# A change to a kernel

A Trainium2 kernel in raw Bass. Each change is traced through the code before it is run; then its result is given, and at the end why.

## The inputs

From the reference program:

~~~python
kernel_name = 'mk_perceiver_d1_seqx_r4_138c11'
~~~

The reference program's inputs, by name, type and shape:

~~~text
x: float32 [32, 64, 256]
ctx_1024: float32 [32, 1601, 256]
L0_xattn_Wq: float32 [256, 256]
L0_xattn_bq: float32 [256]
L0_xattn_Wk: float32 [256, 256]
L0_xattn_bk: float32 [256]
L0_xattn_Wv: float32 [256, 256]
L0_xattn_bv: float32 [256]
L0_xattn_Wp: float32 [256, 256]
L0_xattn_bp: float32 [256]
L0_attn_attn_circuit_params: float32 [16, 16]
L0_attn_ffn_circuit_params: float32 [16]
L0_attn_w1: float32 [1024, 16]
L0_attn_b1: float32 [1024]
L0_attn_w2: float32 [256, 1024]
L0_attn_b2: float32 [256]
L0_attn_gamma1: float32 [256]
L0_attn_beta1: float32 [256]
L0_attn_gamma2: float32 [256]
L0_attn_beta2: float32 [256]
L0_ffn_sg: float32 [704, 256]
L0_ffn_su: float32 [704, 256]
L0_ffn_sd: float32 [256, 704]
L0_ffn_rg: float32 [7, 704, 256]
L0_ffn_ru: float32 [7, 704, 256]
L0_ffn_rd: float32 [7, 256, 704]
L0_ffn_wr: float32 [7, 256]
L0_ffn_rb: float32 [7]
~~~

## The kernel

This version passes the check below. Parts that the changes do not touch are left out, as marked.

~~~python
import numpy as np
from contextlib import ExitStack
import concourse.bass as bass
from concourse import mybir
F32 = mybir.dt.float32
F32R = mybir.dt.float32r
ALU = mybir.AluOpType
ACT = mybir.ActivationFunctionType
AX = mybir.AxisListType
P = 128
B, SQ, D = 32, 64, 256
SK = 1601
H, HD = 16, 16
# ... lines 14 to 16 left out
QK = 4
KT = 13
W = KT * 32
SKP = QK * W
TILES_A_STEP = 2
NT = B * SQ // P
NH = NC * B
KSTEPS = NC * QK
VSTEPS = -(-KT // TILES_A_STEP)
STEPS = KSTEPS + VSTEPS
# ... lines 27 to 38 stand in the diff
FF = 1024
FC = FF // P
E, EI = 7, 704
EC = -(-EI // P)
NEXP = E + 1
TOK = B * SQ
GT = 4
NG = NT // GT
BR = 256
# ... lines 48 to 52 left out
SLOTS = NBLK * BJ
PLACES = (1 + TOPK * NT) * P
ASIDE = 528
COMBINED_IN = {NALL - 3: range(0, 4), NALL - 2: range(4, 9), NALL - 1: range(9, NT)}
# ... lines 57 to 65 stand in the diff
        plan = [[(0, 4), (0, 5), (0, 6)], [(0, 7), (0, 8), (0, 9)], [(0, 10), (0, 11), (0, 12)], [(0, 13), (0, 14), (1, 0)]]
# ... lines 67 to 73 stand in the diff
        self.eng, self.sem, self.n = eng, sem, 0
    def __call__(self, ins):
        self.n += 1
        ins.then_inc(self.sem, 1)
# ... lines 78 to 80 left out
def attention_and_circuit(nc, ctxT, x, wq, bq, wk, bk, wv, bv, wp, rows, ident, marks, x1_scr, x1_mv, x1_by, x1_rs, x1_ex, w1, b1, w2, wr, rb, rows_scr,
                          wgu, wd, tri, counts):
    with ExitStack() as ctx:
        sb = lambda n, s, d=F32: ctx.enter_context(nc.sbuf_tensor(n, s, d))
        ps = lambda n, s: ctx.enter_context(nc.psum_tensor(n, s, F32))
        sem = lambda n: ctx.enter_context(nc.semaphore(n))
# ... lines 87 to 109 left out
        keys = sb("a_keys", [P, NC, QK * KG])
        v_even = sb("a_v0", [P, KT, D])
        q_all, q_own = sb("a_q", [P, NC, TOK]), sb("a_qown", [P, 2, NC, 2, SQ])
        probs = sb("a_probs", [P, RING, HALF, W])
        pT = sb("a_pT", [P, TURNED, HALF, W])
        v_odd = sb("a_v1", [P, KT, D])
        v_of = lambda n: v_odd if n % 2 else v_even
# ... lines 117 to 120 left out
        rows_in = pT[:].rearrange("p s j k -> p (s j k)")
# ... lines 122 to 125 left out
        bq_sb = sb("q_bq", [P, NC])
        bk_sb, bv_sb = sb("a_bk", [P, NC]), sb("a_bv", [P, NC])
        wp_sb = sb("a_wp", [P, NC, D])
        bp_sb = sb("a_bp", [P, D])
# ... lines 130 to 136 stand in the diff
        oT = sb("a_oT", [P, NC, P])
        x_t = sb("a_x", [P, D])
        x_stats = sb("a_xst", [P, 6])
        ps_s, ps_k0, ps_m, ps_o, ps_k1 = ps("a_pss", [P, HALF, 512]), ps("a_psk", [P, 512]), ps("a_psm", [P, 512]), ps("a_pso", [P, 512]), ps("a_psl", [P, 512])
# ... lines 141 to 150 left out
        kv_filled, kv_copied = sem("a_kvf"), sem("a_kvc")
        s_filled, max_ready, max_turned, max_reduced, max_spread, bias_ready = (
            sem("a_sf"), sem("a_mr"), sem("a_mt"), sem("a_mre"), sem("a_ms"), sem("a_br"))
        exp_done, extra_ready, sums_ready, sums_spread, turned = sem("a_ed"), sem("a_er"), sem("a_sur"), sem("a_sus"), sem("a_tu")
        o_filled, total_filled, inverse_ready, sums_filled, o_copied, o_scaled, o_ready = (
            sem("a_of"), sem("a_tf"), sem("a_iv"), sem("a_suf"), sem("a_oc"), sem("a_os"), sem("a_or"))
        bv_laid, bv_filled, bp_ready = sem("a_bvl"), sem("a_bvf"), sem("a_bpr")
        y_filled, x1_biased, x1_ready, x1_summed, x1_free = sem("a_yf"), sem("a_xb"), sem("a_x1r"), sem("a_x1s"), sem("a_x1f")
# ... lines 159 to 186 left out
        PE_ORDER = order(
            "weigh.0 project.0 turn_q.0 expand.0 expand.1 expand.2 expand.3 expand.4 expand.5 expand.6 expand.7 contract.0 turn_q.1 expand.8 "
# ... lines 189 to 195 left out
        tiles = lambda g: slice(GROUPS[g][0], sum(GROUPS[g]))
# ... lines 197 to 201 left out
        Q_FIRST = 2
# ... lines 203 to 210 left out
        def _(sp):
# ... lines 212 to 242 left out
            sp.wait_ge(kv_filled, STEPS * B)
# ... lines 244 to 248 left out
            sp.wait_ge(s_filled, HALF * HALF * NH)
# ... lines 250 to 252 left out
            sp.wait_ge(o_filled, 2 * B)
# ... lines 254 to 265 left out
        def _(pool):
            def ctx_high(n, k, src):
                nc.gpsimd.tensor_tensor(out=tick[:], in0=tick[:], in1=tick[:], op=ALU.mult).then_inc(ticked, 1)
                nc.gpsimd.tensor_copy(c_hi[:, n % 2, k], src).then_inc(ctx_hi_done, 1)
            def ctx_low(n, k, src):
                pool.wait_ge(ctx_hi_done, NC * (n - 1) + k + 1)
                for q in range(QK):
                    cols = slice(q * W, (q + 1) * W)
                    last = nc.gpsimd.tensor_tensor(out=c_lo[:, n % 2, k, cols], in0=src[:, cols], in1=c_hi[:, n % 2, k, cols].bitcast(F32), op=ALU.subtract)
                last.then_inc(ctx_split, 1)
            def own_queries(n):
                pool.wait_ge(q_ready_all, NC * (n // 8 + 1))
                if n > 1:
                    pool.wait_ge(s_filled, HALF * HALF * NC * (n - 1))
                for e in range(2):
                    nc.gpsimd.tensor_scalar(q_own[:, n % 2, :, e, :], q_all[:, :, n * SQ:(n + 1) * SQ], mark[:, e:e + 1], None, ALU.mult).then_inc(q_owned, 1)
            def less_extra(h, i):
# ... lines 283 to 289 left out
                nc.gpsimd.tensor_scalar(extra[:], probs[:, at % RING, :, KG - 1], mark[:, EXTRA], None, ALU.mult).then_inc(extra_ready, 1)
                pool.wait_ge(extra_ready, at + 1)
                nc.gpsimd.tensor_tensor(out=sums[:, h % 2, :, 2 * e + r], in0=esum[:, h % 2, :, 2 * e + r], in1=extra[:], op=ALU.subtract).then_inc(sums_ready, 1)
            def spread_sums(h):
# ... lines 294 to 296 left out
                nc.gpsimd.tensor_tensor(out=sums_in[:].rearrange("p j q b -> p (j q) b"),
                                        in0=inverse[:].unsqueeze(2).to_broadcast([32, 4 * HALF, 32]),
                                        in1=mark[0:32, DIAG].unsqueeze(1).to_broadcast([32, 4 * HALF, 32]), op=ALU.mult).then_inc(sums_spread, 1)
            def gather(h):
                n, m = h // 2, h % 2
                b = n % 2
                pool.wait_ge(o_copied, h + 1)
                nc.gpsimd.tensor_tensor(out=o_part[:, h % 2, 0:P], in0=o_part[:, h % 2, 0:P], in1=o_part[:, h % 2, P:2 * P], op=ALU.mult).then_inc(o_scaled, 1)
# ... lines 305 to 328 left out
            def period(h):
# ... lines 330 to 335 left out
                if n + 2 < B:
                    if k == 0:
                        pool.wait_ge(kv_filled, STEPS * (n + 1))
# ... lines 339 to 352 left out
            def angles_by(n, span):
                pool.wait_ge(x1_summed, 2 * span.stop)
                nc.gpsimd.tensor_scalar(x1_by[:, 1, span], x1_mv[:, span, 0], -1.0 / (2.0 * np.pi), None, ALU.mult).then_inc(by_set, 1)
# ... lines 356 to 360 left out
                nc.gpsimd.tensor_scalar(x1_by[:, 0, span], x1_rs[:, span], 1.0 / (2.0 * np.pi), None, ALU.mult).then_inc(by_set, 1)
                nc.gpsimd.tensor_tensor(out=x1_by[:, 1, span], in0=x1_by[:, 1, span], in1=x1_rs[:, span], op=ALU.mult).then_inc(by_set, 1)
# ... lines 363 to 366 left out
            pool.wait_ge(kv_filled, STEPS * (B - 1))
# ... lines 368 to 370 left out
            angles_by(0, slice(0, NT - 2))
# ... lines 372 to 375 left out
            pool.wait_ge(kv_filled, STEPS * B)
# ... lines 377 to 389 left out
            for i in range(KNOWN_IN, NT - 2):
                last = nc.gpsimd.tensor_scalar(u[:, i, :], x1[:, i, :], x1_by[:, 0, i:i + 1], x1_by[:, 1, i:i + 1], ALU.mult, ALU.add)
# ... lines 392 to 394 left out
            pool.wait_ge(s_filled, HALF * HALF * NH)
            pool.wait_ge(o_filled, NC * (B - 1))
# ... lines 397 to 402 left out
            pool.wait_ge(turned, HALF * NH)
# ... lines 404 to 415 left out
            for stage, g in POOL_ORDER:
                if stage == "by":
                    angles_by(1, slice(NT - 2, NT))
                    continue
                n = int(stage[-1])
                pool.wait_ge(var_done[n], g + 1)
                nc.gpsimd.tensor_tensor(out=rstd[:, tiles(g)], in0=vare[:, tiles(g)], in1=expo[:, tiles(g)], op=ALU.pow).then_inc(rstd_done[n], 1)
        @block.scalar
        def _(act):
# ... lines 425 to 440 stand in the diff
                if h > 1:
                    act.wait_ge(o_ready, h - 1)
                nc.scalar.copy(o_part[:, h % 2, :], ps_o[:, 0:2 * P]).then_inc(o_copied, 1)
            def copy_steps(steps):
                for n, s in steps:
                    at = STEPS * n + s
                    act.wait_ge(kv_filled, at + 1)
                    kind, *of = order_of(n)[s]
                    if kind == "k":
                        m, q = of
                        if n > 0:
                            act.wait_ge(s_filled, HALF * HALF * (NC * (n - 1) + m + 1))
                        nc.scalar.activation(keys[:, m, q * KG:(q + 1) * KG], step_bank(at)[:, 0:KG], ACT.Identity, bias=bk_sb[:, m:m + 1]).then_inc(kv_copied, 1)
                    else:
                        t = of[0]
                        if n > 1:
                            act.wait_ge(o_filled, NC * (n - 1))
                        if t < KT - 1:
                            nc.scalar.copy(v_of(n)[:, t:t + 2, :], step_bank(at)[:].rearrange("p (t d) -> p t d", t=2)).then_inc(kv_copied, 1)
                        else:
                            nc.scalar.activation(v_of(n)[:, t, :], step_bank(at)[:, 0:D], ACT.Identity, scale=mark[:, KEPT]).then_inc(kv_copied, 1)
            def copy_rows(g):
                for k in range(NC):
                    i = NC * g + k
                    act.wait_ge(q_rows_filled, i + 1)
                    nc.scalar.copy(rowsT[:, k, tokens(g)], row_bank(i)).then_inc(q_rows_copied, 1)
            def queries(g):
                act.wait_ge(wq_loaded, 64)
                for m in range(NC):
                    i = NC * g + m
                    act.wait_ge(q_filled, i + 1)
                    nc.scalar.activation(q_all[:, m, tokens(g)], ps_s[:, i % 4, :], ACT.Identity, bias=bq_sb[:, m:m + 1]).then_inc(q_ready_all, 1)
            def angles(i):
# ... lines 474 to 476 left out
                if 2 * i + 1 >= KNOWN_IN:
                    act.wait_ge(kv_filled, STEPS * B)
                for t in range(2 * i, 2 * i + 2):
                    last = nc.scalar.activation(u[:, t, :], x1[:, t, :], ACT.Identity, bias=x1_by[:, 1, t:t + 1], scale=x1_by[:, 0, t:t + 1])
                last.then_inc(centred[0], 1)
            def first_high(k):
                act.wait_ge(first_loaded, 16)
                nc.scalar.copy(c_hi[:, 0, k], first_ctx[:, 0, k, :]).then_inc(ctx0_hi_done, 1)
            act.wait_ge(cleared, 1)
            nc.scalar.activation(esum[:, 0, 0, 0:1], rows_expo[:, 0:1], ACT.Exp).then_inc(cleared, 1)
            copy_rows(0)
            act.wait_ge(w_loaded, 32)
            nc.scalar.copy(w_hi[:], w_raw).then_inc(w_hi_done, 1)
# ... lines 490 to 497 left out
            queries(3)
            act.wait_ge(const_loaded, 16 * CONSTS)
            copy_steps([(0, s) for s in range(FIRST_STEPS)])
            FORMER, LATTER = range(HALF // 2), range(HALF // 2, HALF)
# ... lines 502 to 532 stand in the diff
                    copy_out(h - 1)
                if h + 1 < NH:
                    exponentials(h + 1, 0, LATTER)
                copy_steps(steps[3][1:])
            for h in range(-1, NH):
                period(h)
            act.wait_ge(expo_set, 1)
            act.wait_ge(kv_filled, STEPS * B)
            def centre(g, n, out, src):
# ... lines 542 to 544 left out
                cols = slice(HD if n == 1 and g < Q_FIRST else 0, D)
                for i in each(g):
                    last = nc.scalar.activation(out[:, i, cols], src[:, i, cols], ACT.Identity, bias=shift[:, i:i + 1], scale=rstd[:, i:i + 1])
                last.then_inc(centred[n], 1)
            for stage, g in ACT_ORDER:
# ... lines 550 to 554 left out
                elif stage == "centre_q":
                    act.wait_ge(scale_set[1], g + 1)
                    for i in each(g):
                        last = nc.scalar.activation(a[:, i, 0:HD], t[:, i, 0:HD], ACT.Identity, bias=shift[:, i:i + 1], scale=rstd[:, i:i + 1])
# ... lines 559 to 561 left out
                elif stage == "cos":
# ... lines 563 to 566 left out
                    nc.scalar.activation(by_head(heads, g)[:, :, 0], by_head(t, g)[:, :, 0], ACT.Sin, scale=-TWO_PI)
                    nc.scalar.activation(by_head(c, g)[:, :, 1:HD], by_head(t, g)[:, :, 1:HD], ACT.Sin, scale=-TWO_PI).then_inc(cosines, 1)
                elif stage == "centre1":
                    centre(g, 1, a, t)
                elif stage == "q_cos":
                    act.wait_ge(q_angle, g + 1)
                    act.wait_ge(zeroed, QC_ZERO)
                    nc.scalar.activation(q_heads[:, tiles(g), 0], qn[:, tiles(g), 0], ACT.Sin, scale=-TWO_PI)
                    nc.scalar.activation(qc[:, tiles(g), 1:HD], qn[:, tiles(g), 1:HD], ACT.Sin, scale=-TWO_PI).then_inc(q_cosines, 1)
                elif stage == "exp_table":
                    nc.scalar.activation(first_exp[:], x1_ex[:, 0:1], ACT.Exp)
                elif stage == "copy_q":
# ... lines 579 to 583 left out
                    nc.scalar.copy(qT[0:3 * HD, g % 2, 0:n * P], ps_q[:, 0:n * P]).then_inc(qt_copied, 1)
                elif stage == "relu":
                    i, j, g = g, g % FC, g // FC
                    n = GROUPS[g][1]
                    if j == 0 and g == 0:
                        act.wait_ge(o_filled, 2 * B)
# ... lines 590 to 594 left out
                    nc.scalar.activation(hT[:, g % 2, j, 0:n * P], ps_h[:, i % 2, 0:n * P], ACT.Relu, bias=b1_sb[:, j:j + 1]).then_inc(h_copied, 1)
# ... lines 596 to 599 left out
                elif stage == "copy_x":
                    act.wait_ge(xt_filled, g + 1)
                    if g > 3:
                        act.wait_ge(l_filled, g - 3)
                    nc.scalar.copy(xT[:, g % 4].rearrange("p k d -> p (k d)"), ps_x[:, g % 2, :]).then_inc(xt_copied, 1)
        @block.vector
# ... lines 606 to 629 stand in the diff
                dve.wait_ge(total_filled, h + 1)
                if h > 0:
                    dve.wait_ge(sums_spread, h)
                nc.vector.reciprocal(inverse[:], ps_s[0:32, 0, W:W + 4 * HALF]).then_inc(inverse_ready, 1)
            def residual(t):
                dve.wait_ge(x1_biased, t + 1)
                dve.wait_ge(y_filled, t + 1)
                nc.vector.tensor_tensor(x_t[:], ps_m[:, D:2 * D], x_t[:], ALU.add).then_inc(x1_ready, 1)
                dve.wait_ge(x1_ready, t + 1)
# ... lines 639 to 641 left out
            def row_sums(g):
# ... lines 643 to 649 left out
                span = slice(GT * g, GT * (g + 1))
                nc.vector.tensor_scalar(rows_vare[:, span], rows_mv[:, span, 1], EPS, None, ALU.add).then_inc(rows_var_done, 1)
            def normalise_rows(g):
                dve.wait_ge(pow_done, g + 1)
                for t in range(GT * g, GT * (g + 1)):
                    nc.vector.tensor_scalar(x_sb[:, t, :], x_sb[:, t, :], rows_mv[:, t, 0:1], rows_rstd[:, t:t + 1],
                                            ALU.subtract, ALU.mult).then_inc(norm_done, 1)
# ... lines 657 to 681 left out
            dve.wait_ge(const_loaded, 16 * CONSTS)
            for m in range(NC):
                nc.vector.tensor_copy(oT[:, m, :], bv_sb[:, m:m + 1].to_broadcast([P, P])).then_inc(bv_laid, 1)
            dve.wait_ge(bv_filled, 1)
# ... lines 686 to 709 stand in the diff
            affine_done = {}
            def v(ins):
                ch(ins)
                ch.wait()
# ... lines 714 to 721 left out
            def shift_of(g, n):
                dve.wait_ge(rstd_done[n], g + 1)
                nc.vector.scalar_tensor_tensor(out=shift[:, tiles(g)], in0=mv[:, tiles(g), 0], scalar=-1.0, in1=rstd[:, tiles(g)],
                                               op0=ALU.mult, op1=ALU.mult).then_inc(scale_set[n], 1)
            def many(z, g, width=D):
                return z.unsqueeze(1).to_broadcast([P, GROUPS[g][1], width])
            for stage, g in DVE_ORDER:
# ... lines 729 to 737 left out
                elif stage == "rows":
# ... lines 739 to 741 left out
                    ch(nc.vector.tensor_scalar(q_row[:, 0, :], row[:, G1, 0:HD], 1.0 / (2.0 * np.pi), None, ALU.mult))
                    ch(nc.vector.tensor_scalar(q_row[:, 1, :], row[:, B1, 0:HD], 1.0 / (2.0 * np.pi), 0.25, ALU.mult, ALU.add))
                    ch.wait()
                elif stage == "scan":
                    dve.wait_ge(cosines, g + 1)
                    v(nc.vector.tensor_tensor_scan(f(t), f(c), f(heads), 0.0, ALU.mult, ALU.add))
                elif stage == "residual":
                    v(nc.vector.scalar_tensor_tensor(out=f(t), in0=f(u), scalar=2.0 * np.pi, in1=f(t), op0=ALU.mult, op1=ALU.add))
# ... lines 750 to 752 left out
                elif stage == "q_angles":
# ... lines 754 to 758 left out
                    v(nc.vector.tensor_tensor(z(qx), a[:, tiles(g), 0:HD], many(q_row[:, 0, :], g, HD), ALU.mult))
# ... lines 760 to 762 left out
                elif stage == "affine":
                    dve.wait_ge(centred[1], g + 1)
                    v(nc.vector.tensor_tensor(t[:, tiles(g), :], a[:, tiles(g), :], many(row[:, G1, :], g), ALU.mult))
                    affine_done[g] = ch(nc.vector.tensor_tensor(t[:, tiles(g), :], t[:, tiles(g), :], many(ffn_row[:], g), ALU.add))
                elif stage == "circuit":
                    n = GROUPS[g][1]
                    dve.wait_ge(q_cosines, g + 1)
                    v(nc.vector.tensor_tensor_scan(f(qs), f(qc), f(q_heads), 0.0, ALU.mult, ALU.add))
# ... lines 771 to 780 left out
                elif stage == "second":
                    dve.wait_ge(centred[2], g + 1)
                    z = lambda y: y[:, tiles(g), :]
                    v(nc.vector.tensor_tensor(z(a), z(a), many(row[:, G2, :], g), ALU.mult))
# ... lines 785 to 792 left out
        def _(pe):
# ... lines 794 to 797 left out
            def step(n, s):
                at = STEPS * n + s
                if at > 1:
                    pe.wait_ge(kv_copied, at - 1)
                if s == 0 and n > 0:
                    pe.wait_ge(ctx_split, NC * n)
                bank, slot = step_bank(at), n % 2
                kind, *of = order_of(n)[s]
                if kind == "k":
                    m, q = of
                    for k in range(NC):
                        mm = three(bank[:, 0:W], [w[:, 0, k, m * P:(m + 1) * P] for w in (w_hi, w_lo)],
                                   [c[:, slot, k].rearrange("p (t g a) -> p g t a", g=QK, a=32)[:, q] for c in (c_hi, c_lo)], k == 0, k == NC - 1)
                else:
                    for t in range(of[0], min(of[0] + TILES_A_STEP, KT)):
                        for k in range(NC):
                            mm = three(bank[:, (t % 2) * D:(t % 2 + 1) * D], [c[:, slot, k, P * t:P * (t + 1)] for c in (c_hi, c_lo)], [w[:, 1, k, :] for w in (w_hi, w_lo)], k == 0, k == NC - 1)
                mm.then_inc(kv_filled, 1)
            def scores(h, i):
                n, m = h // 2, h % 2
                at = HALF * h + i
                e, r = quads(h)[i]
                if i == 0:
                    pe.wait_ge(q_owned, 2 * n + 2)
                    last_step = max(z for z, of in enumerate(order_of(n)) if of[0] == "k" and of[1] == m)
                    pe.wait_ge(kv_copied, STEPS * n + last_step + 1)
                if at == 0:
                    pe.wait_ge(q_ready_all, NC * NG)
                for j in range(HALF):
                    if at > 0:
                        pe.wait_ge(max_ready, HALF * (at - 1) + j + 1)
                    for g in range(QK):
# ... lines 830 to 867 stand in the diff
                pe.wait_ge(sums_spread, h + 1)
                for j in range(HALF):
                    for e in range(2):
                        mm = nc.tensor.matmul(ps_o[32 * j:32 * j + 32, P + SQ * e:P + SQ * (e + 1)], mark[0:32, PARITY[e]],
                                              sums_in[:, j, 2 * e:2 * e + 2].rearrange("p q b -> p (q b)"), start=True, stop=True)
# ... lines 873 to 879 stand in the diff
            def turn_rows(g):
                pe.wait_ge(norm_done, GT * (g + 1))
                for k in range(NC):
                    i = g * NC + k
                    if i >= 4:
                        pe.wait_ge(q_rows_copied, i - 3)
                    for j in range(GT):
                        mm = nc.tensor.transpose(row_bank(i)[:, j * P:(j + 1) * P], x_sb[:, GT * g + j, k * P:(k + 1) * P], a_id_sb[:])
                    mm.then_inc(q_rows_filled, 1)
            def project_in(g):
                pe.wait_ge(q_rows_copied, NC * (g + 1))
                for m in range(NC):
# ... lines 892 to 894 left out
                    for k in range(NC):
                        mm = nc.tensor.matmul(ps_s[:, i % 4, :], wq_sb[:, k, m * P:(m + 1) * P],
                                              rowsT[:, k, tokens(g)], start=(k == 0), stop=(k == NC - 1))
                    mm.then_inc(q_filled, 1)
# ... lines 899 to 906 left out
            project_in(3)
            pe.wait_ge(w_split, 1)
            pe.wait_ge(ctx0_split, NC)
            pe.wait_ge(cleared, 3)
            for s in range(FIRST_STEPS):
                step(0, s)
            scores(0, 0)
            pe.wait_ge(bv_laid, NC)
# ... lines 915 to 959 stand in the diff
                period(h)
            def idle_work(n):
                for _ in range(n):
                    nc.tensor.matmul(ps_f[:, 1, 0:D], id_sb[:], w2_sb[:, 0, :], start=True, stop=True)
# ... lines 964 to 970 stand in the diff
                elif stage == "project":
                    project_out(NT - 1)
                elif stage == "turn_q":
                    t0, n = GROUPS[g]
# ... lines 975 to 979 left out
                    for j in range(n):
                        mm = nc.tensor.transpose(ps_q[:, j * P:(j + 1) * P], qt[:, t0 + j].rearrange("p s d -> p (s d)").bitcast(F32), id_sb[:])
                    mm.then_inc(qt_filled, 1)
# ... lines 983 to 993 left out
                elif stage == "contract":
# ... lines 995 to 999 left out
                    for j in range(2):
                        n = 2 * g + j - GROUPS[at][0]
                        for m in range(FC):
                            mm = nc.tensor.matmul(ps_f[:, g % 2, j * D:(j + 1) * D], hT[:, at % 2, m, n * P:(n + 1) * P], w2_sb[:, m, :],
                                                  start=(m == 0), stop=(m == FC - 1))
                    mm.then_inc(f_filled, 1)
                elif stage == "turn_x":
# ... lines 1007 to 1012 left out
                    for j in range(2):
                        for k in range(NC):
                            mm = nc.tensor.transpose(ps_x[:, g % 2, (NC * j + k) * P:(NC * j + k + 1) * P], a[:, 2 * g + j, k * P:(k + 1) * P], id_sb[:])
                    mm.then_inc(xt_filled, 1)
                elif stage == "logits":
                    pe.wait_ge(xt_copied, g + 1)
                    for j in range(2):
                        i = 2 * g + j
                        for k in range(NC):
                            mm = nc.tensor.matmul(ps_l[:, i * E:(i + 1) * E], xT[:, g % 4, NC * j + k, :], wr_sb[:, k, :], start=(k == 0), stop=(k == NC - 1))
                    mm.then_inc(l_filled, 1)
    return x1, id_sb, gu_raw, d_raw, tri_sb, cnt_sb, lg
def experts(nc, out_stored, rows_scr, ys_scr, wgu, wd, acc, id_sb, gu_raw, d_raw, tri_sb, cnt_sb, lg, out):
    with ExitStack() as ctx:
        sb = lambda n, s, d=F32: ctx.enter_context(nc.sbuf_tensor(n, s, d))
        ps = lambda n, s: ctx.enter_context(nc.psum_tensor(n, s, F32))
        sem = lambda n: ctx.enter_context(nc.semaphore(n))
# ... lines 1030 to 1052 left out
        taken, ranks, going, again = (sb(f"e_{n}", [P, E, NT]) for n in ("tk", "rk", "go", "ag"))
# ... lines 1054 to 1074 left out
        HALVES = (slice(0, 3 * 2 * P), slice(3 * 2 * P, 2 * EI))
# ... lines 1076 to 1133 left out
        def _(pool):
            def split_d(w, s, nth):
# ... lines 1136 to 1139 left out
                nc.gpsimd.tensor_tensor(out=tick[:], in0=tick[:], in1=tick[:], op=ALU.mult).then_inc(ticked, 1)
# ... lines 1141 to 1160 left out
            nc.gpsimd.tensor_tensor(out=values[:, :, 0:SLOTS], in0=values[:, :, SLOTS:].bitcast(F32),
                                    in1=iota[:, 1:1 + KT2].unsqueeze(2).to_broadcast([P, KT2, SLOTS]), op=ALU.mult).then_inc(high_values, 1)
# ... lines 1163 to 1175 left out
        def _(dve):
# ... lines 1177 to 1184 left out
            def split_gu(w, s, z):
                dve.wait_ge(gu_hi_done, 2 * w + z + 1)
                cols = HALVES[z]
                nc.vector.tensor_tensor(gu_lo[:, s, :, cols], gu_raw[:, s, :, cols], gu_hi[:, s, :, cols].bitcast(F32),
                                        ALU.subtract).then_inc(gu_split, 1)
            def gate(b, s, c):
# ... lines 1191 to 1194 left out
                nc.vector.tensor_tensor(hidden(s, c), up, silu[0:P if c < EC - 1 else REST, c % 2, :], ALU.mult).then_inc(h_done, 1)
# ... lines 1196 to 1224 left out
            def route():
# ... lines 1226 to 1232 left out
                nc.vector.tensor_tensor(taken[:].rearrange("p e t -> p t e"), top[:, 0], top[:, 1], ALU.add).then_inc(taken_ready, 1)
# ... lines 1234 to 1340 left out
        def _(act):
            def split_rows(b, s):
                act.wait_ge(x_filled, b + 1)
                nc.scalar.copy(x_hi[:, s].rearrange("p k r -> p (k r)"), ps_x[:, s, :]).then_inc(x_hi_done, 1)
            def split_gu(w, s, z, nth):
                if z == 0 and nth > 0:
                    act.wait_ge(gu_loaded[s], 16 * nth)
                cols = HALVES[z]
                nc.scalar.copy(gu_hi[:, s, :, cols], gu_raw[:, s, :, cols]).then_inc(gu_hi_done, 1)
# ... lines 1350 to 1356 left out
            def split_h(b, s, c):
# ... lines 1358 to 1362 left out
                nc.scalar.copy(h_hi[r, s, c, :], hidden(s, c)).then_inc(h_hi_done, 1)
            split_gu(0, 1, 0, 0)
            act.wait_ge(exp_in, 1)
            nc.scalar.activation(pr[:], pr[:], ACT.Exp).then_inc(exp_done, 1)
# ... lines 1367 to 1369 left out
            def body(it):
                for s in range(2):
# ... lines 1372 to 1376 left out
                    if b == TABLE_BLOCK:
                        act.wait_ge(table_filled, 1)
                        nc.scalar.copy(table_b[:], ps_x[:, 1, SLOTS:2 * SLOTS]).then_inc(table_split, 1)
                    gate(b, s, 2)
                    split_h(b, s, 1)
                    if b == 1:
                        act.wait_ge(high_values, 1)
                        nc.scalar.activation(values[:, :, SLOTS:], values[:, :, SLOTS:].bitcast(F32), ACT.Identity, scale=lane).then_inc(value_ready, 1)
# ... lines 1385 to 1406 left out
        def _(pe):
# ... lines 1408 to 1411 left out
            def turn_rows(b, s):
# ... lines 1413 to 1420 left out
                for k in range(NC):
                    for j in range(BJ):
                        mm = nc.tensor.transpose(ps_x[:, s, k * BR + j * P:k * BR + (j + 1) * P], xb[:, s, j, k * P:(k + 1) * P], id_sb[:])
                mm.then_inc(x_filled, 1)
            def gate_up(b, s, c):
# ... lines 1426 to 1429 left out
                for half in range(2 if c < EC - 1 else 1):
                    cols = slice((2 * c + half) * P, (2 * c + half + 1) * P)
                    for k in range(NC):
                        mm = three(bank[:, half * BR:(half + 1) * BR], [z[:, w, k, cols] for z in (gu_hi, gu_lo)],
# ... lines 1434 to 1439 left out
            def down(b, s):
# ... lines 1441 to 1448 left out
                for j in range(BJ):
                    for c in range(EC):
# ... lines 1451 to 1455 left out
                        else:
                            nc.tensor.matmul(out, h_hi[:, s, c, rows], d_lo[:, w, c, :], start=False, stop=False)
                            mm = nc.tensor.matmul(out, h_hi[:, s, c, rows], d_hi[:, w, c, :], start=False, stop=True)
# ... lines 1459 to 1477 left out
            def rank_sums():
                pe.wait_ge(taken_ready, 1)
                for i, within in enumerate((tri_sb, one_sb)):
                    mm = nc.tensor.matmul(ps_y[:, 0, i * D:i * D + NT * E], within[:], taken[:].rearrange("p e t -> p (e t)"), start=True, stop=True)
                mm.then_inc(ranks_filled, 1)
            def fill_table():
                pe.wait_ge(low_hot_ready, 4)
                pe.wait_ge(value_ready, 1)
                for c in range(KT2):
                    mm = nc.tensor.matmul(ps_x[:, 1, 0:2 * SLOTS], low_hot[:, c, :], values[:, c, :], start=(c == 0), stop=(c == KT2 - 1))
# ... lines 1488 to 1515 left out
        cut = EI - EI % P
# ... lines 1517 to 1551 left out
~~~

## The check

Each version is built for the chip and then run in the instruction-level simulator with its race detector on. The run must end, and the outputs must be finite and agree with the reference within bounds. A version can fail by a data race, a semaphore race, a deadlock, NaN or inf, wrong values, a read of memory that it has not written, or a refusal by the build. The simulator fills memory that was never written with NaN and refuses most reads of bytes that still belong to an earlier tile.

## Change 1, to the kernel above

~~~diff
--- before.py
+++ after.py
@@ -27,12 +27,11 @@
 K = lambda m, q: ("k", m, q)
 V = lambda t: ("v", t)
 STEP_ORDER = [K(0, 0), K(0, 1), K(0, 2), K(0, 3), V(0), V(2), K(1, 0), V(4), K(1, 1), K(1, 2), K(1, 3), V(6), V(8), V(10), V(12)]
-FIRST_TILES = 8
 FIRST_ORDER = [K(0, 0), K(0, 1), K(0, 2), K(0, 3), K(1, 0), K(1, 1), V(0), K(1, 2), K(1, 3), V(2), V(4), V(6), V(8), V(10), V(12)]
 FIRST_STEPS = QK
 order_of = lambda n: STEP_ORDER if n else FIRST_ORDER
 HALF = PAIRS // NC
-RING, TURNED = 5, 6
+RING, TURNED = 6, 5
 OWN, DIAG, EXTRA, KEPT, PARITY = slice(0, 2), slice(2, 34), slice(34, 35), slice(35, 36), (slice(36, 68), slice(68, 100))
 SCALE = float(HD) ** 0.5
 EPS = 1e-5
@@ -57,9 +56,9 @@
 TWO_PI_PARTS = (6.28125, 2.0 * np.pi - 6.28125)
 ROUND = 12582912.0
 def quads(h):
-    return ((1, 0), (1, 1), (0, 0), (0, 1)) if h % 3 == 1 else ((0, 0), (0, 1), (1, 0), (1, 1))
+    return ((1, 1), (0, 0), (0, 1), (1, 0)) if h % 2 else ((0, 0), (0, 1), (1, 0), (1, 1))
 def turned_slot(h, i):
-    return (i, (4, 5, 0, 1)[i], 2 + i)[h % 3]
+    return 4 if h % 2 and i == 0 else i
 def steps_in(h):
     n = h // 2
     if h < 0:
@@ -67,7 +66,7 @@
     elif h % 2 == 0:
         plan = [[(n + 1, 1)], [(n + 1, 2), (n + 1, 3)], [(n + 1, 4), (n + 1, 5)], [(n + 1, 6), (n + 1, 7), (n + 1, 8)]]
     else:
-        plan = [[(n + 1, 9)], [(n + 1, 10), (n + 1, 11)], [(n + 1, 12), (n + 1, 13)], [(n + 1, 14), (n + 2, 0)]]
+        plan = [[], [(n + 1, 9), (n + 1, 10), (n + 1, 11)], [(n + 1, 12), (n + 1, 13)], [(n + 1, 14), (n + 2, 0)]]
     return [[z for z in quarter if z[0] < B] for quarter in plan]
 class Chain:
     def __init__(self, eng, sem):
@@ -130,7 +129,7 @@
         a_id_sb = sb("a_id", [P, P])
         mark = sb("a_marks", [P, 100])
         tick = sb("a_tick", [P, 1])
-        nmax, lowest, bias = sb("a_nmax", [P, 2, 2 * HALF]), sb("a_low", [2 * HALF, 2, 32]), sb("a_bias", [P, 4, 2 * HALF])
+        nmax, lowest, bias = sb("a_nmax", [P, 2, HALF * HALF]), sb("a_low", [HALF * HALF, 2, 32]), sb("a_bias", [P, 2, HALF * HALF])
         esum, extra, sums = sb("a_esum", [P, 2, HALF, 4]), sb("a_ex", [P, HALF]), sb("a_sums", [P, 2, HALF, 4])
         sums_in = sb("a_sin", [32, HALF, 4, 32])
         inverse, o_part = sb("a_inv", [32, HALF * 4]), sb("a_op", [P, 2, 4 * SQ])
@@ -425,16 +424,15 @@
             def exponentials(h, i, some=range(HALF)):
                 at = HALF * h + i
                 e, r = quads(h)[i]
-                group = 2 * h + i // 2
-                act.wait_ge(bias_ready, group + 1)
+                act.wait_ge(bias_ready, h + 1)
                 for j in some:
                     z = probs[:, at % RING, j, 0:KG]
-                    at_bias = HALF * (i % 2) + j
-                    nc.scalar.activation(z, z, ACT.Exp, bias=bias[:, group % 4, at_bias:at_bias + 1], scale=-1.0,
+                    at_bias = HALF * i + j
+                    nc.scalar.activation(z, z, ACT.Exp, bias=bias[:, h % 2, at_bias:at_bias + 1], scale=-1.0,
                                          accum_out=esum[:, h % 2, j, 2 * e + r:2 * e + r + 1]).then_inc(exp_done, 1)
-            def copy_bias(group):
-                act.wait_ge(max_spread, group + 1)
-                nc.scalar.copy(bias[:, group % 4, :], ps_m[:, P:P + 2 * HALF]).then_inc(bias_ready, 1)
+            def copy_bias(h):
+                act.wait_ge(max_spread, h + 1)
+                nc.scalar.copy(bias[:, h % 2, :], ps_m[:, P:P + HALF * HALF]).then_inc(bias_ready, 1)
             def copy_out(h):
                 act.wait_ge(o_filled, h + 1)
                 act.wait_ge(sums_filled, h + 1)
@@ -502,31 +500,22 @@
             def period(h):
                 steps = steps_in(h)
                 if h >= 0:
-                    exponentials(h, 1, FORMER)
-                    copy_bias(2 * h + 1)
-                    exponentials(h, 1, LATTER)
+                    exponentials(h, 1)
                 copy_steps(steps[0])
                 for i in ANGLES_IN.get((h, 1), ()):
                     angles(i)
                 if h >= 0:
-                    exponentials(h, 2, FORMER)
-                copy_steps(steps[1][:1])
+                    exponentials(h, 2)
                 for i in ANGLES_IN.get((h, 2), ()):
                     angles(i)
+                copy_steps(steps[1])
                 if h >= 0:
-                    exponentials(h, 2, LATTER)
-                copy_steps(steps[1][1:])
-                if h + 1 < NH:
-                    copy_bias(2 * h + 2)
-                if h >= 0:
-                    exponentials(h, 3, FORMER)
-                copy_steps(steps[2][:1])
-                if h >= 0:
-                    exponentials(h, 3, LATTER)
+                    exponentials(h, 3)
                 for i in ANGLES_IN.get((h, 3), ()):
                     angles(i)
-                copy_steps(steps[2][1:])
+                copy_steps(steps[2])
                 if h + 1 < NH:
+                    copy_bias(h + 1)
                     exponentials(h + 1, 0, FORMER)
                 copy_steps(steps[3][:1])
                 if h > 0:
@@ -606,24 +595,23 @@
         def _(dve):
             def take_scores(h, i):
                 at = HALF * h + i
-                group = 2 * h + i // 2
                 if at >= RING:
                     dve.wait_ge(sums_ready, at - RING + 1)
                     dve.wait_ge(turned, at - RING + 1)
                 elif at == 2:
                     dve.wait_ge(ctx_split, NC)
                 for j in range(HALF):
-                    at_max = HALF * (i % 2) + j
+                    at_max = HALF * i + j
                     dve.wait_ge(s_filled, HALF * at + j + 1)
                     nc.vector.tensor_scalar(probs[:, at % RING, j, 0:KG], ps_s[:, j, 0:KG], -SCALE, None,
-                                            ALU.mult, ALU.min, accum_out=nmax[:, group % 2, at_max:at_max + 1]).then_inc(max_ready, 1)
-            def reduce_max(group):
-                dve.wait_ge(max_turned, group + 1)
-                nc.vector.tensor_reduce(lowest[:, group % 2, :], ps_m[0:2 * HALF, 0:P].rearrange("u (g b) -> u b g", g=QK), AX.X, ALU.min).then_inc(max_reduced, 1)
+                                            ALU.mult, ALU.min, accum_out=nmax[:, h % 2, at_max:at_max + 1]).then_inc(max_ready, 1)
+            def reduce_max(h):
+                dve.wait_ge(max_turned, h + 1)
+                nc.vector.tensor_reduce(lowest[:, h % 2, :], ps_m[0:HALF * HALF, 0:P].rearrange("u (g b) -> u b g", g=QK), AX.X, ALU.min).then_inc(max_reduced, 1)
             def turn(h, i):
                 at = HALF * h + i
                 dve.wait_ge(exp_done, HALF * (at + 1))
-                if i >= 2 and h > 0:
+                if i == 1 and h > 0:
                     dve.wait_ge(o_filled, h)
                 nc.vector.transpose(pT[:, turned_slot(h, i)].rearrange("p j k -> p (j k)"), probs[:, at % RING].rearrange("p j k -> p (j k)")).then_inc(turned, 1)
             def invert(h):
@@ -686,24 +674,26 @@
             nc.vector.tensor_tensor(bp_sb[:], ps_o[:, D:2 * D], bp_sb[:], ALU.add).then_inc(bp_ready, 1)
             def period(h):
                 for i in range(HALF):
+                    taken = (h + 1, i + 1) if i < HALF - 1 else (h + 2, 0)
                     if i == 2 and h > 0:
                         if h + 1 < NH:
-                            dve.wait_ge(s_filled, HALF * (HALF * (h + 1) + i) + 1)
+                            dve.wait_ge(s_filled, HALF * (HALF * (h + 1) + 3) + 1)
                         invert(h - 1)
-                    if h + 1 < NH:
-                        take_scores(h + 1, i)
+                    if taken[0] < NH:
+                        take_scores(*taken)
                     if h >= 0:
                         turn(h, i)
-                    if i % 2 == 1 and h + 1 < NH:
-                        reduce_max(2 * (h + 1) + i // 2)
                     if i == 1 and h % 4 == 1 and h > 4:
                         residual(h // 4 - 1)
+                    if i == 2 and h + 1 < NH:
+                        reduce_max(h + 1)
                     if h == NH - 1:
                         for z in TURNS_IN[i]:
                             if z == 0:
                                 dve.wait_ge(s_filled, HALF * HALF * NH)
                             round_turns(z)
                             leave_turns(z)
+            take_scores(0, 0)
             for h in range(-1, NH):
                 period(h)
             ch = Chain(dve, dv)
@@ -830,38 +820,32 @@
                         mm = nc.tensor.matmul(ps_s[32 * g:32 * g + 32, j, 0:KG], q_own[32 * j:32 * j + 32, n % 2, m, e, 32 * r:32 * r + 32],
                                               keys[32 * j:32 * j + 32, m, g * KG:(g + 1) * KG], start=True, stop=True)
                     mm.then_inc(s_filled, 1)
-            def turn_max(group):
-                pe.wait_ge(max_ready, 2 * HALF * (group + 1))
-                if group > 0:
-                    pe.wait_ge(bias_ready, group)
-                nc.tensor.transpose(ps_m[0:2 * HALF, 0:P], nmax[:, group % 2, :], a_id_sb[:]).then_inc(max_turned, 1)
-            def spread_max(group):
-                pe.wait_ge(max_reduced, group + 1)
+            def turn_max(h):
+                pe.wait_ge(max_ready, HALF * HALF * (h + 1))
+                if h > 0:
+                    pe.wait_ge(bias_ready, h)
+                nc.tensor.transpose(ps_m[0:HALF * HALF, 0:P], nmax[:, h % 2, :], a_id_sb[:]).then_inc(max_turned, 1)
+            def spread_max(h):
+                pe.wait_ge(max_reduced, h + 1)
                 for g in range(QK):
-                    mm = nc.tensor.matmul(ps_m[32 * g:32 * g + 32, P:P + 2 * HALF], lowest[:, group % 2, :], a_id_sb[0:2 * HALF, 0:2 * HALF], start=True, stop=True)
+                    mm = nc.tensor.matmul(ps_m[32 * g:32 * g + 32, P:P + HALF * HALF], lowest[:, h % 2, :], a_id_sb[0:HALF * HALF, 0:HALF * HALF],
+                                          start=True, stop=True)
                 mm.then_inc(max_spread, 1)
-            def weigh(h, some):
+            def weigh(h):
                 n, m = h // 2, h % 2
-                if some.start == 0:
-                    pe.wait_ge(turned, HALF * (h + 1))
-                    pe.wait_ge(kv_copied, STEPS * (n + 1))
-                    if h > 0:
-                        pe.wait_ge(o_copied, h)
-                for t in some:
+                pe.wait_ge(turned, HALF * (h + 1))
+                pe.wait_ge(kv_copied, STEPS * (n + 1))
+                if h > 0:
+                    pe.wait_ge(o_copied, h)
+                for t in range(KT):
                     for j in range(HALF):
                         p = HALF * m + j
-                        cols = slice(32 * t, 32 * t + 32)
-                        if h % 3 == 1:
-                            moving = pT[:].rearrange("p (e r) j k -> p e r j k", r=2)[:, 0:3:2, :, j, cols]
-                        else:
-                            first = h % 3
-                            moving = pT[:, first:first + 4, j, cols]
-                        mm = nc.tensor.matmul(ps_o[32 * j:32 * j + 32, 0:P], v_of(n)[:, t, 32 * p:32 * p + 32], moving, start=(t == 0), stop=(t == KT - 1))
-                if some.stop == KT:
-                    mm.then_inc(o_filled, 1)
+                        mm = nc.tensor.matmul(ps_o[32 * j:32 * j + 32, 0:P], v_of(n)[:, t, 32 * p:32 * p + 32],
+                                              pT[:, h % 2:h % 2 + HALF, j, 32 * t:32 * t + 32], start=(t == 0), stop=(t == KT - 1))
+                mm.then_inc(o_filled, 1)
             def total(h):
                 pe.wait_ge(sums_ready, HALF * (h + 1))
-                pe.wait_ge(max_ready, min(HALF * (HALF * (h + 2) + 1) + 1, HALF * HALF * NH))
+                pe.wait_ge(max_ready, min(HALF * (HALF * (h + 2) + 2) + 1, HALF * HALF * NH))
                 nc.tensor.matmul(ps_s[0:32, 0, W:W + 4 * HALF], mark[:, DIAG], sums[:, h % 2].rearrange("p j q -> p (j q)"),
                                  start=True, stop=True).then_inc(total_filled, 1)
             def spread(h):
@@ -873,7 +857,7 @@
                 mm.then_inc(sums_filled, 1)
             def project_out(t):
                 pe.wait_ge(o_ready, 4 * t + 4)
-                pe.wait_ge(bias_ready, min(8 * t + 12, 2 * NH))
+                pe.wait_ge(bias_ready, min(4 * t + 6, NH))
                 for e in range(NC):
                     mm = nc.tensor.matmul(ps_m[:, D:2 * D], oT[:, e, :], wp_sb[:, e, :], start=(e == 0), stop=(e == NC - 1))
                 mm.then_inc(y_filled, 1)
@@ -915,45 +899,41 @@
             for m in range(NC):
                 mm = nc.tensor.matmul(ps_o[:, D:2 * D], oT[:, m, :], wp_sb[:, m, :], start=(m == 0), stop=(m == NC - 1))
             mm.then_inc(bv_filled, 1)
+            scores(0, 1)
             def period(h):
                 steps = steps_in(h)
                 if h + 1 < NH:
-                    scores(h + 1, 1)
-                if h >= 0:
-                    spread_max(2 * h + 1)
+                    scores(h + 1, 2)
+                if h > 0:
+                    weigh(h - 1)
                 for z in steps[0]:
                     step(*z)
                 if h > 0:
-                    weigh(h - 1, range(FIRST_TILES))
-                if h > 0:
                     total(h - 1)
                 if h + 1 < NH:
-                    scores(h + 1, 2)
-                for z in steps[1][:1]:
-                    step(*z)
+                    scores(h + 1, 3)
                 if h % 4 == 1 and h > 4:
                     project_out(h // 4 - 1)
-                if h + 1 < NH:
-                    turn_max(2 * h + 2)
-                for z in steps[1][1:]:
-                    step(*z)
-                if h > 0:
-                    weigh(h - 1, range(FIRST_TILES, KT))
-                if h + 1 < NH:
-                    scores(h + 1, 3)
-                    if h % 4 == 1 and h > 4:
-                        pe.wait_ge(x1_ready, h // 4)
-                    spread_max(2 * h + 2)
-                for z in steps[2]:
+                for z in steps[1]:
                     step(*z)
                 if h + 2 < NH:
                     scores(h + 2, 0)
+                if h + 1 < NH:
+                    if h % 4 == 1 and h > 4:
+                        pe.wait_ge(x1_ready, h // 4)
+                    turn_max(h + 1)
+                for z in steps[2][:1]:
+                    step(*z)
+                if h + 1 < NH:
+                    spread_max(h + 1)
+                for z in steps[2][1:]:
+                    step(*z)
+                if h + 2 < NH:
+                    scores(h + 2, 1)
                 for z in steps[3][:1]:
                     step(*z)
                 if h > 0:
                     spread(h - 1)
-                if h + 1 < NH:
-                    turn_max(2 * h + 3)
                 for z in steps[3][1:]:
                     step(*z)
             for h in range(-1, NH):
@@ -964,7 +944,7 @@
             for stage, g in PE_ORDER:
                 if stage == "weigh":
                     total(NH - 1)
-                    weigh(NH - 1, range(KT))
+                    weigh(NH - 1)
                     pe.wait_ge(loaded, 16 * 7)
                     idle_work(6)
                     spread(NH - 1)
~~~

### Trace

1. The diff, hunk by hunk.
 - Constants: `FIRST_TILES` is removed, `RING` goes 5→6 and `TURNED` 6→5.
 - `quads`/`turned_slot`: new visiting order and pT slots by parity of h.
 - `steps_in`: the odd plan moves step 9 into quarter 1.
 - Tiles: `nmax` [P,2,16], `lowest` [16,2,32], `bias` [P,2,16].
 - ACT: one bias copy per h; exponentials and copies are reordered.
 - DVE: `take_scores` runs one quad further ahead, there is one `reduce_max` per h, and the `o_filled` wait sits at i == 1.
 - PE: one `turn_max`/`spread_max` per h, unsplit `weigh`, new `total` and `project_out` thresholds, and a new period order with `scores(0, 1)` ahead of the loop.

2. Numbers. The old text covers 4 j's in two halves and 13 tiles, and `quads` has four entries, so HALF = 4, NC = 2, NH = 64, STEPS = 8+7 = 15. One probs or pT slot is 4·416 = 1664 floats. Together they stay at 11 slots. `nmax` grows by 64 bytes per partition, `bias` stays at 32 floats, and `lowest` stays at 64 floats on its partitions. No large growth.

3. pT order. Even h: slots 0..3 hold (0,0),(0,1),(1,0),(1,1), read by `pT[:, 0:4]`. Odd h: i=0 is (1,1) in slot 4, and i=1,2,3 are (0,0),(0,1),(1,0) in slots 1,2,3. `pT[:, 1:5]` gives the same e,r order. The moving operand is 4·32 = 128 columns, matching `ps_o[.., 0:P]`.

4. Can a turn overwrite a slot still being weighed? `turn(h, 0)` has no `o_filled` wait of its own. For h=1 it writes fresh slot 4 while `weigh(0)` reads 0..3. For h=2 it writes slot 0, last read by `weigh(0)`; `turn(1, 1)` already waited `o_filled >= 1` on the same queue. For h=3, slot 4 was read by `weigh(1)`, covered by `turn(2, 1)` waiting for 2. Slots 1..3 sit behind `turn(h, 1)`'s own wait. Closed by `if i == 1 and h > 0`.

5. Probs ring. In period h trip i, DVE takes at = 4h+5+i. The wait is `turned >= at-5 = 4h+i`, met by `turn(h, i-1)`, issued just before. For i=3, `take_scores(h+2, 0)` needs 4h+3, and `turn(h, 2)` is before it. `sums_ready >= at-5` covers Pool's reader. First trips: at 0..5 fill six slots, and at=6 waits for turned 1. At=2 keeps its `ctx_split` wait.

6. Maximum path. `take_scores(h, i)` writes nmax column 4i+j of slot h%2; `turn_max(h)` waits for 16(h+1), i.e. all 16. The transpose gives [16,128]; `reduce_max` reads 16 partitions; `spread_max` uses [16,32] against a [16,16] identity and gives [32,16]. `at_bias = 4i+j` matches. Reuse: `take_scores(h+2, 0)` follows `reduce_max(h+1)`, which waited `max_turned >= h+2`, hence `turn_max(h)` is long over. `lowest` slot reuse is behind `turn_max` waiting `bias_ready`. Bias slot (h+1)%2 was last read by `exponentials(h-1, 3)` earlier on ACT; DVE's `turn(h-1, 3)` waited for its `exp_done` before `reduce_max(h+1)`, `spread_max(h+1)` waits for that `max_reduced`, and `copy_bias(h+1)` waits for `max_spread`, so that read is over; and every exponential waits on `bias_ready`.

7. Bank ps_m. `turn_max(h+1)` waits `bias_ready >= h+1`, so ACT's read of round h is over. `project_out(t)` runs at h = 4t+5 and waits 4t+6 = h+1, the same point. DVE's residual read is closed before the next write by `pe.wait_ge(x1_ready, h // 4)`, ahead of `turn_max`. The last projection waits min(66,64)=64, reachable. The Trainium skill's PSUM page makes any two engines on one bank and quadrant a collision, and each pair here has a wait.

8. Bank 0 of ps_s. `total(h-1)` waits `max_ready >= 4(4(h+1)+2)+1`, so the read of scores(h+1,2) bank 0 is over, and that call is the preceding score group. `scores(h+1, 3)` j=0 then writes columns below W. `invert(h-1)` waits s_filled 4(4(h+1)+3)+1, so that write is done; the next bank 0 write, `scores(h+2, 0)`, needs `take_scores(h+1, 3)`, after invert. At h=63 the total threshold is capped at 1024.

9. Do keys exist for earlier scores? Period -1: `scores(1, 0)` needs kv_copied 9; steps 0..9 precede it. Even h: `scores(h+2, 0)` needs index 3, in quarter 1. Odd h: it needs index 10, and quarter 1 is 9,10,11. ACT copies quarter 1 before anything that depends on these scores. Overwriting keys waits s_filled 16(2(n-1)+m+1), and the scores counted by that wait precede those steps.

10. Cycle search, even period. PE: scores(h+1,2), weigh, step 1, total, scores(h+1,3), steps 2,3, scores(h+2,0), turn_max, 4, spread_max, 5, scores(h+2,1), 6, spread, 7, 8. ACT: exp1, 1, exp2, 2,3, exp3, 4,5, bias, exp, 6, copy_out, exp, 7,8. Step 6 needs copy 4, before the bias copy. Step 8 needs copy 6, behind the bias copy, which needs spread_max, already issued. DVE's `turn(h, 1)` needs weigh(h-1), which needs only earlier turns. `reduce_max` sits in trip 2, before `take_scores(h+2, 0)`, so scores(h+2,1) is reachable. The odd period: step 11 needs copy 9, behind exp 2 only. No cycle appears.

11. Does Pool close one? Its period is left out. `spread(h-1)` now follows `take_scores(h+2, 0)`, needing sums_ready 4h+3. Formerly it followed scores(h+2,0), which needed `take_scores(h+1, 3)` at 4h+7, with RING 5 also sums_ready 4h+3. The demand on Pool is equal. `scores(h+2, 0)` still precedes spread, and exponentials 1..3 of h do not depend on it.

12. V buffers: batch n+1 copies wait o_filled 2n, met by weigh(2n-1) at the head of PE period 2n. ps_o: weigh waits `o_copied`, and copy_out waits both fills.

13. Start: scores(0,1) needs `take_scores(0, 0)`, placed after DVE's bp addition; the bv matmul is issued before it, so no circle. `rows_in` over pT shrinks from 9984 to 8320 floats; its carving is left out, though x rows plus rowsT (4096 each) make 8192, which would fit.

14. Forecast: the riskiest new access is `turn(h, 0)` into slot 0 or 4 without its own wait, closed by the preceding period's `turn(h-1, 1)` wait. Every printed count and bank order closes; the residue is unseen aliases of pT. A pass is expected.

Verdict before the run: it passes the check (chance of passing: 87 in 100).

### Result

The version passed the check. It also gave the right result on a Trainium2 chip.

## Why change 1 passed

A near version deadlocked:

~~~text
DeadlockException: Deadlock detected!
simulate(): machine quiescent with 64 timeline(s) still parked — deadlock:
  core 0 I-10652: parked on SemWait { wait: SyncWait { sync_type: semaphore, id: 131, ant_name: Some("a_mr"), wait_mode: sem_ge_imm, wait_value: Some(1), wait_reg: None }, receive_overhead_ns: 29 }
  core 0 I-2956: parked on SemWait { wait: SyncWait { sync_type: semaphore, id: 128, ant_name: Some("a_kvf"), wait_mode: sem_ge_imm, wait_value: Some(5), wait_reg: None }, receive_overhead_ns: 8 }
[cut]
~~~

From that version to this one:

~~~diff
--- before.py
+++ after.py
@@ -896,9 +896,9 @@
                 step(0, s)
             scores(0, 0)
-            scores(0, 1)
             pe.wait_ge(bv_laid, NC)
             for m in range(NC):
                 mm = nc.tensor.matmul(ps_o[:, D:2 * D], oT[:, m, :], wp_sb[:, m, :], start=(m == 0), stop=(m == NC - 1))
             mm.then_inc(bv_filled, 1)
+            scores(0, 1)
             def period(h):
                 steps = steps_in(h)
~~~

The easiest place to break is the start-up order between the tensor and vector queues. `scores(0, 1)` has at = 1, so for j = 0 it waits for `max_ready` of 4·(1−1)+0+1 = 1. Only `take_scores(0, 0)` can raise that count. The change puts it before the vector loop, after `dve.wait_ge(bv_filled, 1)` and the `bp_sb` addition. `bv_filled` is raised by `mm.then_inc(bv_filled, 1)` on the tensor queue. The passing text issues that matmul first and `scores(0, 1)` second, so the wait can be met.

The near version had `scores(0, 1)` before the bv matmuls. The tensor queue then parks on `a_mr` at 1, as the message shows, while the vector queue would be held at `bv_filled`. That second wait lies in the cut part of the message, so it is inferred. The wait on `a_kvf` at 5 is likely the scalar queue's copy of step index 4, since only FIRST_STEPS = 4 steps precede the loop.

The rule comes from the code: each queue reaches its waits in issue order. The kernel before the change had the first `scores(h + 1, 1)` inside `period(-1)`, after the bv matmuls.

The trace in hindsight. The forecast was right. Step 13 decided it: it names the `take_scores(0, 0)` dependency and the bv matmul issued first, which is exactly what the near version broke.

Step 10 has two false statements. "which needs only earlier turns" is wrong: `weigh` also waits for `kv_copied` at STEPS·(n+1) and for `o_copied`. Both are supplied by earlier periods, so no cycle follows. "behind exp 2 only" is wrong: in an odd period copy 9 follows `exponentials(h, 1)` and `exponentials(h, 2)`; both wait on a bias copied one period earlier.

Steps 11 and 13 rested partly on left-out lines, the Pool period and the carving of `rows_in`. The pass settles both doubts for this program, and the chip run agrees on the values.

To carry over. When a change issues work ahead of a pipelined loop, list the one-time handshakes before that loop on each queue. Check that no early wait needs an increment which the other queue issues only after a result from behind that wait.
